# A change to a kernel

A Trainium2 kernel in raw Bass. Each change is traced through the code before it is run; then its result is given, and at the end why.

## The inputs

From the reference program:

~~~python
kernel_name = 'mk_gps_d1_gnn_r32_6e814c'
~~~

The reference program's inputs, by name, type and shape:

~~~text
x: float32 [3125, 256]
src: int32 [50000]
dst: int32 [50000]
L0_gnn_W: float32 [8, 256, 256]
L0_gnn_att_src: float32 [8, 256]
L0_gnn_att_dst: float32 [8, 256]
L0_gnn_bias_gat: float32 [8, 256]
L0_gnn_gate_weights: float32 [8]
L0_gnn_ln_gamma: float32 [256]
L0_gnn_ln_beta: float32 [256]
L0_gnn_Wo: float32 [256, 256]
L0_gnn_bo: float32 [256]
L0_mix_w_norm1: float32 [256]
L0_mix_w_qkv: float32 [256, 768]
L0_mix_w_out: float32 [256, 256]
L0_mix_b_out: float32 [256]
L0_mix_w_norm2: float32 [256]
L0_ffn_gate_w: float32 [256, 16]
L0_ffn_gate_b: float32 [16]
L0_ffn_w1: float32 [16, 256, 512]
L0_ffn_b1: float32 [16, 512]
L0_ffn_w2: float32 [16, 512, 256]
L0_ffn_b2: float32 [16, 256]
L0_ffn_gamma: float32 [256]
L0_ffn_beta: float32 [256]
~~~

## The kernel

This version passes the check below. Parts that the changes do not touch are left out, as marked.

~~~python
from contextlib import ExitStack
import concourse.bass as bass
from concourse import mybir
P = 128
N, D, H = 3125, 256, 8
KD = D // P
NT = -(-N // P)
NP = NT * P
LAST = N - (NT - 1) * P
NE = 50000
CHUNKS = -(-NE // P)
DW = P // H
WINDOWS = -(-N // DW)
STEPS = CHUNKS + WINDOWS - 1
G, HG = 16, 8
GROUPS = -(-STEPS // G)
SJ = -(-(GROUPS * G) // P)
SP_ = SJ * P
ONE, AS = D, D + 1
# ... lines 20 to 27 left out
HD = D // QH
E, F, FK = 16, 512, 512 // P
# ... lines 30 to 37 stand in the diff
I32, U32 = mybir.dt.int32, mybir.dt.uint32
ALU = mybir.AluOpType
ACT = mybir.ActivationFunctionType
AX = mybir.AxisListType
ds = bass.ds
class Count:
    def __init__(self, sem, n=1, base=0):
        self.sem, self.n, self.base = sem, n, base
    def at(self, t, k=None):
        return self.base + t * self.n + (self.n if k is None else k)
    def again(self, tiles):
        return Count(self.sem, self.n, self.at(tiles - 1))
    def then(self, tiles, n=1):
        return Count(self.sem, n, self.at(tiles - 1))
def wait(eng, count, t, k=None):
    v = count.at(t, k)
    if not isinstance(v, int) or v > 0:
        eng.wait_ge(count.sem, v)
def pipeline(eng, n, stages, U=2, extra=2, between=None):
    L = max(lag for lag, _ in stages)
    start = L + extra
    turns = (n - start) // U
    for tau in range(start):
        for lag, stage in stages:
            if 0 <= tau - lag < n:
                t = tau - lag
                stage(t, t % U, t // U)
    if between:
        between()
    with eng.Fori(0, turns) as i:
        for u in range(U):
            for lag, stage in stages:
                t = start + u - lag
                stage(i * U + t, t % U, i + t // U)
    for tau in range(start + turns * U, n + L):
        for lag, stage in stages:
            if 0 <= tau - lag < n:
                t = tau - lag
                stage(t, t % U, t // U)
def tile(T, t, lo, hi):
    return T[:, t, lo:hi] if isinstance(t, int) else T[:, ds(t, 1), lo:hi].rearrange("p t f -> p (t f)")
def col(T, t, n=1):
    return T[:, t * n:t * n + n] if isinstance(t, int) else T[:, ds(t * n, n)]
def row(T, t):
    return T[t * P:(t + 1) * P, :] if isinstance(t, int) else T[ds(t * P, P), :]
def at_row(ap):
    return bass.IndirectOffsetOnAxis(ap=ap, axis=0)
class Line:
    def __init__(self, sem):
        self.sem, self.n = sem, 0
    def on(self, eng):
        self.eng = eng
        return self
    def do(self, ins):
        ins.then_inc(self.sem, 1)
        self.n += 1
        self.eng.wait_ge(self.sem, self.n)
class Loads:
    def __init__(self, sem):
        self.sem, self.n = sem, 0
    def expect(self, n):
        self.n += n
    def wait(self, eng, but=0):
        eng.wait_ge(self.sem, 16 * (self.n - but))
def build(nc, a, out):
    with ExitStack() as top:
        def dram(name, shape, dt=F32):
            return nc.dram_tensor(name, shape, dt, kind="Internal").ap()
        def sb(name, shape, dt=F32, ctx=top):
            return ctx.enter_context(nc.sbuf_tensor(name, shape, dt))
        def ps(ctx, name, shape=(P, 512)):
            return ctx.enter_context(nc.psum_tensor(name, list(shape), F32))
        def sem(name):
# ... lines 111 to 120 stand in the diff
        o += 16 + SJ
        tile_win, dst_no = cst[:, o:o + 2 * NT].rearrange("p (j t) -> p j t", t=NT), cst[:, o + 2 * NT:o + 2 * NT + 1]
# ... lines 123 to 125 left out
        from_end, part_row = cst[:, o:o + E], cst[:, o + E:o + 2 * E]
        o += 2 * E
        minus, same_head = cst[:, o:o + P], cst[:, o + P:o + 2 * P]
# ... lines 129 to 141 stand in the diff
        qT = qT_x2.rearrange("p (k n) -> p k n", k=KD)
# ... lines 143 to 153 left out
        consts = Loads(sem("consts_loaded"))
        moves = Loads(sem("sp_moved"))
        s_gate = sem("s_gate")
# ... lines 157 to 166 left out
        with ExitStack() as ctx:
# ... lines 168 to 222 left out
            with nc.Block() as block:
                @block.sync
                def _(sp):
                    sp.dma_start(cst[:, :], a["cst"][:, :]).then_inc(consts.sem, 16)
# ... lines 227 to 236 left out
                    def store(t, c, r):
                        wait(sp, a_sb, t)
                        sp.sem_inc(s_gate, 1)
                        wait(sp, copied, t)
                        sp.sem_inc(s_gate, 1)
                        sp.dma_start(row(node_rows, t), tile(xna, t, 0, RW)).then_inc(moves.sem, 16)
# ... lines 243 to 375 left out
                def _(dve):
                    line = v_chain.on(dve)
                    dve.memset(eps[:, 0:1], LN_EPS)
                    dve.memset(eps[:, 1:2], RMS_EPS)
                    dve.memset(eps[:, 2:3], 0.0)
# ... lines 381 to 387 stand in the diff
                    dve.wait_ge(ends_ps, 2)
                    for j in range(SJ):
                        line.do(dve.tensor_scalar(junk[:, :], pE[:, 0:C1], step_no[:, j:j + 1], None, ALU.is_lt, ALU.add, accum_out=cs[:, 0, j:j + 1]))
# ... lines 391 to 523 left out
            after = sb("after", [P, P], ctx=ctx)
# ... lines 525 to 543 left out
            mm_ = sb("mm", [P, SJ, P], ctx=ctx)
# ... lines 545 to 572 left out
            lm_in, chain_ps, share, rs_ps = qk_sb.then(NT), a_sb.then(NT, 2), Count(sem("share"), 2), kv_done.then(NT)
# ... lines 574 to 937 left out
                    def store(i):
                        def stage(g):
                            k = 2 * g + i
                            for q in range(PARTS):
                                wait(sp, acced, g, i * HG + (q + 1) * HP)
                                sp.dma_start(agg_rows[k * HG + q * HP:k * HG + (q + 1) * HP, :, :].rearrange("s p f -> p s f"),
                                             acc[:, k % VA, q * HP:(q + 1) * HP, 0:D]).then_inc(s_agg[k % VA], 16)
                        return stage
# ... lines 946 to 967 left out
        y_all = sb("y_all", [P, NT, D], ctx=node_ctx)
        al = sb("al", [P, 2, NT, H], ctx=node_ctx)
        with ExitStack() as ctx:
# ... lines 971 to 977 left out
            md_win = dram("md_win", (2 * P * DW, 2 * H))
# ... lines 979 to 987 stand in the diff
            free_in, zero_in = sem("free_in"), sem("zero_in")
            cleared = sem("b2_in")
            AG = sb("AG", [P, 2, H, D], ctx=ctx)
# ... lines 991 to 994 left out
            gtb = sb("gtb", [P, E], ctx=ctx)
# ... lines 996 to 1007 stand in the diff
            yt = sb("yt", [P, 2, D], ctx=ctx)
            yT = sb("yT", [P, 2, KD, P], ctx=ctx)
            pA = [ps(ctx, f"pa{i}") for i in range(4)]
            pW, pG, pX, pY = ps(ctx, "pW_"), ps(ctx, "pG_"), ps(ctx, "pX_"), ps(ctx, "pY_")
            consts.expect(4 + KD)
            s_AG, s_xo = [sem(f"s_AG{c}") for c in range(2)], [sem(f"s_xo{c}") for c in range(2)]
            lr_in, own_in, agg_in, aT_ps = Count(sem("lr_in")), Count(sem("own_in")), Count(sem("agg_in")), Count(sem("aT_ps"), 4)
            aT_a, aT_v, w_ps = Count(sem("aT_a"), 2), Count(sem("aT_v"), 2), Count(sem("w_ps"))
            nT_ps, nT_sb, g_ps, yT_ps, yT_sb = (Count(sem(n)) for n in ("nT_ps", "nT_sb", "g_ps", "yT_ps", "yT_sb"))
            s_scat = [sem(f"s_scat{c}") for c in range(2)]
            xt = sb("xt", [P, 2, D], ctx=ctx)
# ... lines 1019 to 1025 stand in the diff
            y_sum, y_mom, y_std, y_inv, y_out = y_norm = norm_counts("y")
            def clear(eng, half):
                eng.wait_ge(zero_in, 3)
                eng.wait_ge(free_in, 1)
                for e in range(half, E, 3):
                    first = eng.value_load(free_row[0:1, e:e + 1], min_val=0, max_val=E * PART - P)
                    eng.dma_start(xs_rows[ds(first, P), :], fill_row[:, :]).then_inc(s_scat[0] if half == 2 else cleared, 16)
            with nc.Block() as block:
                @block.sync
                def _(sp):
                    sp.dma_start(wn2[:, :], a["mix_w_norm2"].partition_broadcast(P)).then_inc(consts.sem, 16)
                    sp.wait_ge(s_mdw, 32)
# ... lines 1038 to 1040 left out
                    sp.dma_start(mdg[:, :, :, :], md_win[0:NP, :].rearrange("(t p) (i h) -> p t i h", p=P, h=H)).then_inc(moves.sem, 16)
                    moves.expect(1)
                    for k in range(KD):
                        sp.dma_start(W[:, k, :, :], a["W"][:, k * P:(k + 1) * P, :].rearrange("h p d -> p h d")).then_inc(consts.sem, 16)
# ... lines 1045 to 1071 stand in the diff
                        wait(pool, agg_in, t - 2)
                        pool.sem_inc(s_gate, 1)
                        pool.tensor_copy(lr[:, c:c + 1], col(last_row, t)).then_inc(lr_in.sem, 1)
# ... lines 1075 to 1078 left out
                    def with_bias(t, c, r):
# ... lines 1080 to 1082 left out
                    def with_x(t, c, r):
# ... lines 1084 to 1093 left out
                        pool.sem_inc(s_gate, 1)
                        pool.tensor_tensor(tile(x2, t, 0, D), tile(x2, t, 0, D), xt[:, c, :], ALU.add).then_inc(x_sum.sem, 1)
# ... lines 1096 to 1115 stand in the diff
                @block.scalar
                def _(act):
                    act.activation(ms[:, :], ms[:, :], ACT.Sqrt, bias=eps[:, 1:2]).then_inc(rms_in, 1)
                    act.wait_ge(al_in, 1)
                    act.activation(es[:, 2:4, :, :], es[:, 2:4, :, :], ACT.Exp).then_inc(al_ex, 1)
                    act.wait_ge(al_done, 1)
                    def scaled(t, c, r):
# ... lines 1123 to 1129 left out
                    def own_rows(t, c, r):
# ... lines 1131 to 1141 left out
                    def root(i, counts):
                        def stage(t, c, r):
                            wait(act, counts[1], t)
                            act.activation(st[:, c, i, 7:8], st[:, c, i, 7:8], ACT.Sqrt, bias=eps[:, 0:1]).then_inc(counts[2].sem, 1)
                        return stage
# ... lines 1147 to 1150 left out
                    def copy_y(t, c, r):
# ... lines 1152 to 1154 left out
                    def keep_y(t, c, r):
                        wait(act, y_out, t)
                        act.sem_inc(s_gate, 1)
                        act.activation(tile(y_all, t, 0, D), yt[:, c, :], ACT.Copy).then_inc(y_kept.sem, 1)
                    def move_y(t, c, r):
                        wait(act, y_kept, t)
# ... lines 1161 to 1174 stand in the diff
                    consts.wait(pe)
# ... lines 1176 to 1228 left out
                def _(dve):
                    def neighbours(lo, hi):
                        def stage(t, c, r):
                            if lo == 0:
                                dve.wait_ge(s_AG[c], (r + 1) * 16)
                                wait(dve, own_in, t)
                            for h in range(lo, hi):
                                ins = dve.scalar_tensor_tensor(out=own[:, c, h, :], in0=AG[:, c, h, :], scalar=al[:, 0, t, h:h + 1] if isinstance(t, int) else al[:, 0, ds(t, 1), h:h + 1].rearrange("p t h -> p (t h)"),
                                                               in1=own[:, c, h, :], op0=ALU.mult, op1=ALU.add)
                            if hi == H:
                                ins.then_inc(agg_in.sem, 1)
                        return stage
# ... lines 1241 to 1272 left out
                    def normalise(i, counts):
                        def stage(t, c, r):
                            wait(dve, counts[3], t)
                            if i:
                                wait(dve, yT_ps, t - 2)
                                wait(dve, y_kept, t - 2)
                            dve.tensor_scalar(yt[:, c, :] if i else res[:, c, :], source(i, t, c), st[:, c, i, 6:7], st[:, c, i, 7:8],
                                              ALU.subtract, ALU.mult).then_inc(counts[4].sem, 1)
                        return stage
                    def logits(t, c, r):
                        wait(dve, lg_ps, t)
                        wait(dve, rank_ps, t - 2)
                        dve.tensor_tensor(lgt[:, c, 0, :], pY[:, D:D + E], gtb[:, :], ALU.add).then_inc(lg_in.sem, 1)
                    def top(i):
# ... lines 1287 to 1293 stand in the diff
                                wait(dve, pick_kept, t - 2)
                            wait(dve, picked, t, i)
                            if step == 0:
                                ins = dve.tensor_reduce(value(k), lgt[:, c, k, :], AX.X, ALU.max)
# ... lines 1298 to 1306 stand in the diff
                                wait(dve, rank_ps, t - 1)
                                ins = dve.tensor_tensor(both[:, c, :], one_hot(0), one_hot(1), ALU.add)
                            ins.then_inc(picked.sem, 1)
                        return stage
                    def place(i):
                        def stage(t, c, r):
                            wait(dve, placed, t, i)
                            if i == 0:
                                wait(dve, rank_ps, t)
                                wait(dve, placed, t - 1)
                                ins = dve.tensor_tensor(tk[:, c, 1, :], pY[:, D + E:D + 2 * E], used[:, :], ALU.add)
                            elif i == 1:
                                ins = dve.tensor_tensor(used[:, :], pY[:, D + 2 * E:D + 3 * E], used[:, :], ALU.add)
                            elif i == 2:
                                ins = dve.tensor_tensor(prod2[:, c, :, :], tk[:, c, 1, :].unsqueeze(1).to_broadcast([P, 2, E]),
                                                        pick[:, c, 0:2 * E].rearrange("p (k e) -> p k e", k=2), ALU.mult)
                            elif i == 3:
                                ins = dve.tensor_reduce(pick[:, c, 2 * E:2 * E + 2], prod2[:, c, :, :], AX.X, ALU.add)
                            else:
                                if not isinstance(r, int) or r > 0:
                                    dve.wait_ge(s_scat[c], r * 32)
                                if isinstance(t, int) and t == NT - 1:
                                    ins = dve.scalar_tensor_tensor(out=slot_x[:, c, :], in0=pick[:, c, 2 * E:2 * E + 2], scalar=is_node, in1=spare_row, op0=ALU.mult, op1=ALU.add)
                                else:
# ... lines 1331 to 1336 stand in the diff
                    dve.reciprocal(ms[:, :], ms[:, :]).then_inc(scale_in, 1)
# ... lines 1338 to 1351 left out
                    PICK, L = [(7, top(i)) for i in range(10)], [(8, place(i)) for i in range(5)]
# ... lines 1353 to 1359 stand in the diff
                    dve.sem_inc(free_in, 1)
                    line.do(dve.tensor_tensor(te[:, 0, :], used[:, :], part_row, ALU.subtract))
                    line.do(dve.tensor_scalar(ti[:, :], te[:, 0, :], float(P - 1), None, ALU.add))
                    line.do(dve.tensor_scalar(ti[:, :], ti[:, :], 7, None, ALU.arith_shift_right))
                    line.do(dve.tensor_copy(te[:, 0, :], ti[:, :]))
                    line.do(dve.tensor_tensor_scan(te[:, 1, :], ones[:, 0:E], te[:, 0, :], 0.0, ALU.mult, ALU.add))
# ... lines 1366 to 1381 stand in the diff
        w2 = sb("w2", [P, E, FK, D], ctx=experts_ctx)
# ... lines 1383 to 1386 left out
        def load_weights(eng, e):
            eng.dma_start(w1[:, e, :, :], a["ffn_w1"][e, :, :].rearrange("(k p) f -> p k f", p=P)).then_inc(s_w[e % WS], 16)
            eng.dma_start(w2[:, e, :, :], a["ffn_w2"][e, :, :].rearrange("(k p) f -> p k f", p=P)).then_inc(s_w[e % WS], 16)
# ... lines 1390 to 1414 stand in the diff
                return eng.value_load(expert_of[0:1, j:j + 1] if isinstance(j, int) else expert_of[0:1, ds(j, 1)], min_val=0, max_val=E - 1)
# ... lines 1416 to 1431 stand in the diff
                    load_weights(sp, 0)
                    sp.dma_start(b1[:, :, :], a["ffn_b1"][:, :, :]).then_inc(consts.sem, 16)
# ... lines 1434 to 1446 left out
                    sp.dma_start(gb[:, :], a["ffn_gamma"].partition_broadcast(P)).then_inc(consts.sem, 16)
# ... lines 1448 to 1454 stand in the diff
                    sp.wait_ge(s_out, 16 * NT)
# ... lines 1456 to 1470 stand in the diff
                        e = expert(act, j)
                        wait(act, he_ps, j)
                        wait(act, ye_ps, j - 2)
                        act.sem_inc(s_gate, 1)
                        for f in range(FK):
# ... lines 1476 to 1499 stand in the diff
                        wait(pe, xeT_sb, j)
# ... lines 1501 to 1515 left out
                def _(dve):
# ... lines 1517 to 1520 left out
                    def take_w1(j, c, r):
# ... lines 1522 to 1526 left out
                    def add_b2(j, c, r):
                        if isinstance(j, int) and j == 0:
                            dve.wait_ge(b2_in, b2_from + 16)
                        e = expert(dve, j)
                        wait(dve, ye_ps, j)
# ... lines 1532 to 1591 stand in the diff
    p = np.arange(P)
    same_step = (p[:, None] // DW == np.arange(HG)[None, :]).repeat(H, axis=1)
    same_window = p[:, None] % (P // DW) == p[None, :] // DW
    window_in_tile = (np.arange(2)[None, :, None] * P + p[:, None, None]) // (P // DW) == np.arange(NT)[None, None, :]
    window_in_tile = window_in_tile.reshape(P, 2 * NT)
    parts = [np.eye(P), p[:, None] < p[None, :], np.ones((P, P)), same_window, np.tile(np.arange(16), (P, 1)),
             p[:, None] + P * np.arange(SJ)[None, :], window_in_tile, (p % DW)[:, None], same_step,
# ... lines 1599 to 1605 stand in the diff
    g = {k: np.asarray(v) for k, v in inputs.items()}
    x = np.zeros((NP, D), g["x"].dtype)
# ... lines 1608 to 1621 left out
    a["tile_no"] = np.arange(TILES, dtype=np.float32).reshape(1, -1)
# ... lines 1623 to 1635 left out
~~~

## The check

Each version is built for the chip and then run in the instruction-level simulator with its race detector on. The run must end, and the outputs must be finite and agree with the reference within bounds. A version can fail by a data race, a semaphore race, a deadlock, NaN or inf, wrong values, a read of memory that it has not written, or a refusal by the build. The simulator fills memory that was never written with NaN and refuses most reads of bytes that still belong to an earlier tile.

## Change 1, to the kernel above

~~~diff
--- before.py
+++ after.py
@@ -30,8 +30,8 @@
 TILES = (2 * N + E * (P - 1)) // P
 SLOTS = TILES * P
 PART = NP + P
-REC = 2 * E + 5
-XW = D + 4
+REC = 2 * E + 4
+XW = D + 5
 SPARE = E * PART
 LN_EPS, RMS_EPS, ATT_EPS = 1e-5, 1e-6, 1e-6
 F32 = mybir.dt.float32
@@ -111,10 +111,10 @@
             return top.enter_context(nc.semaphore(name))
         node_rows = dram("node_rows", (NP, RW))
         ad_rows = dram("ad_rows", (NP, H))
-        v_rows = dram("v_rows", (NP + P, D))
+        g_rows = dram("g_rows", (2 * NP + P, D))
         xs_rows = dram("xs_rows", (SPARE + 3 * P, XW))
         agg_rows = dram("agg_rows", (GROUPS * G, P, D))
-        cst = sb("cst", [P, 4 * P + 16 + SJ + 2 * NT + 1 + HG * H + 2 * E + 2 * P + G + 4 + NT + 1])
+        cst = sb("cst", [P, 4 * P + 16 + SJ + 2 * NT + 1 + HG * H + 2 * E + 2 * P + G + 4 + 2 * NT + 1])
         ident, tri, ones, same_win = (cst[:, i * P:(i + 1) * P] for i in range(4))
         o = 4 * P
         iota16, step_no = cst[:, o:o + 16], cst[:, o + 16:o + 16 + SJ]
@@ -129,13 +129,11 @@
         o += 2 * P
         own_step, slot_code = cst[:, o:o + G], cst[:, o + G:o + G + 1]
         is_node, spare_row = cst[:, o + G + 1:o + G + 2], cst[:, o + G + 2:o + G + 4]
-        tok_no = cst[:, o + G + 4:o + G + 5 + NT]
+        place_no = cst[:, o + G + 4:o + G + 5 + 2 * NT]
         eps = sb("eps", [P, 3])
         last_row = sb("last_row", [P, NT], U32)
         last_step = sb("last_step", [P, 2], U32)
-        tok = sb("tok", [P, NT + 1], U32)
         used = sb("used", [P, E])
-        e_code = sb("e_code", [P, TILES])
         expert_of = sb("expert_of", [1, TILES], I32)
         row_of = sb("row_of", [1, TILES], I32)
         qT_x2 = sb("qT_x2", [P, NT * D])
@@ -381,7 +379,6 @@
                     line.do(dve.memset(vv[:, :, :, P:P + 1], 1.0))
                     consts.wait(dve)
                     line.do(dve.tensor_scalar(end_i[:, :], end_i[:, :], 4, None, ALU.arith_shift_right))
-                    line.do(dve.tensor_copy(tok[:, :], tok_no))
                     line.do(dve.tensor_scalar(ends[:, 0, :], end_i[:, :], -1.0, float(WINDOWS - 1), ALU.mult, ALU.add))
                     dve.tensor_tensor(ends[:, 1, :], ends[:, 0, :], ends[:, 2, :], ALU.add).then_inc(end_ready, 1)
                     line.do(dve.tensor_scalar(cs[:, 5, :], step_no, -1.0, None, ALU.add))
@@ -979,9 +976,9 @@
             s_mdw, al_in, al_ex, al_done, scale_in = sem("s_mdw"), sem("al_in"), sem("al_ex"), sem("al_done"), sem("scale_in")
             lr = sb("lr", [P, 2], U32, ctx)
             ti = sb("ti", [P, E], I32, ctx)
-            tj = sb("tj", [P, 2, TILES, E], ctx=ctx)
-            tv = sb("tv", [P, 4, TILES], ctx=ctx)
-            jn = sb("jn", [P, TILES], ctx=ctx)
+            tj = sb("tj", [1, 2, TILES, E], ctx=ctx)
+            tv = sb("tv", [1, 4, TILES], ctx=ctx)
+            jn = sb("jn", [1, TILES], ctx=ctx)
             free_row = sb("free_row", [1, E], I32, ctx)
             fill_row = sb("fill_row", [P, XW], ctx=ctx)
             te = sb("te", [P, 3, E], ctx=ctx)
@@ -996,12 +993,12 @@
             xg = sb("xg", [P, 2, D], ctx=ctx)
             lgt = sb("lgt", [P, 2, 2, E], ctx=ctx)
             tk = sb("tk", [P, 2, 2, E], ctx=ctx)
-            last = sb("last_equal", [P, 2], ctx=ctx)
+            last = sb("last_equal", [P, 2, 2], ctx=ctx)
             both = sb("both", [P, 2, E], ctx=ctx)
             pick = sb("pick", [P, 2, REC], ctx=ctx)
             prod2 = sb("prod2", [P, 2, 2, E], ctx=ctx)
             slot_x = sb("slot_x", [P, 2, 2], U32, ctx)
-            ysc = sb("ysc", [P, 2, XW], ctx=ctx)
+            ysc = sb("ysc", [P, 2, 2, XW], ctx=ctx)
             res = sb("res", [P, 2, D], ctx=ctx)
             st = sb("st", [P, 2, 2, 8], ctx=ctx)
             nT = sb("nT", [P, 2, KD, P], ctx=ctx)
@@ -1019,7 +1016,8 @@
             hw_in = Count(sem("hw_in"))
             s_xt, x_sum = [sem(f"s_xt{c}") for c in range(2)], Count(sem("x_sum"), 4)
             picked, rank_ps, placed, pick_kept, y_moved = Count(sem("picked"), 10), Count(sem("rank_ps")), Count(sem("placed"), 5), Count(sem("pick_kept")), Count(sem("y_moved"))
-            lg_ps, lg_in, xg_in, xo_in, y_kept, tok_in = (Count(sem(n)) for n in ("lg_ps", "lg_in", "xg_in", "xo_in", "y_kept", "tok_in"))
+            lg_ps, lg_in, xg_in, xo_in, y_kept = (Count(sem(n)) for n in ("lg_ps", "lg_in", "xg_in", "xo_in", "y_kept"))
+            tail_in = Count(sem("tail_in"))
             def norm_counts(name):
                 return [Count(sem(name + "_sum")), Count(sem(name + "_mom"), 2), Count(sem(name + "_std")), Count(sem(name + "_inv")), Count(sem(name + "_out"))]
             r_sum, r_mom, r_std, r_inv, r_out = r_norm = norm_counts("res")
@@ -1045,27 +1043,23 @@
                     sp.dma_start(betb[:, :], a["ffn_beta"].partition_broadcast(P)).then_inc(consts.sem, 16)
                     sp.dma_start(gtw[:, :, :], a["ffn_gate_w"].rearrange("(k p) n -> p k n", p=P)).then_inc(consts.sem, 16)
                     sp.dma_start(gtb[:, :], a["ffn_gate_b"].partition_broadcast(P)).then_inc(consts.sem, 16)
-                    sp.dma_start(jn[:, :], a["tile_no"][0, :].partition_broadcast(P)).then_inc(consts.sem, 16)
-                    def store(t, c, r):
-                        wait(sp, y_kept, t)
-                        sp.dma_start(row(v_rows, t), tile(y_all, t, 0, D)).then_inc(s_xo[c], 16)
+                    sp.dma_start(jn[:, :], a["tile_no"][:, :]).then_inc(consts.sem, 16)
                     def load_x(t, c, r):
                         wait(sp, x_sum, t - 2)
                         sp.dma_start(xt[:, c, :], row(a["x"], t)).then_inc(s_xt[c], 16)
                     for c in range(NT // HX):
                         sp.dma_start(x2[:, c * HX:(c + 1) * HX, :], mix_rows[c * HX * P:(c + 1) * HX * P, :].rearrange("(t p) f -> p t f", p=P)).then_inc(s_hx[min(c, 1)], 16)
-                    pipeline(sp, NT, [(0, load_x), (7, store)])
+                    pipeline(sp, NT, [(0, load_x)])
                     clear(sp, 0)
                     sp.dma_start(xs_rows[SPARE:SPARE + P, :], fill_row[:, :]).then_inc(cleared, 16)
-                    sp.dma_start(v_rows[NP:NP + P, :], fill_row[:, 0:D]).then_inc(cleared, 16)
-                    for c in range(2):
-                        sp.wait_ge(s_xo[c], 16 * len(range(c, NT, 2)))
-                    sp.wait_ge(cleared, 16 * (E - len(range(2, E, 3)) + 2))
+                    sp.wait_ge(cleared, 16 * (E - len(range(2, E, 3)) + 1))
                 @block.gpsimd
                 def _(pool):
                     pool.memset(fill_row[:, 0:D], 0.0).then_inc(zero_in, 1)
                     pool.memset(fill_row[:, D + 1:XW], 0.0).then_inc(zero_in, 1)
-                    pool.tensor_copy(fill_row[:, D:D + 1].bitcast(U32), tok[:, NT:NT + 1]).then_inc(zero_in, 1)
+                    pool.tensor_copy(fill_row[:, D:D + 1].bitcast(U32), place_no[:, 2 * NT:2 * NT + 1]).then_inc(zero_in, 1)
+                    pool.memset(ysc[:, :, 0, D + 1:D + 2], 1.0)
+                    pool.memset(ysc[:, :, 1, D + 1:D + 2], 0.0)
                     for j in range(2):
                         pool.indirect_dma_start(mdw[:, j, :], None, md_rows.rearrange("(s d) m -> s (d m)", d=DW), at_row(last_step[:, j:j + 1])).then_inc(s_mdw, 16)
                     def gather(t, c, r):
@@ -1096,20 +1090,15 @@
                     def with_beta(t, c, r):
                         wait(pool, y_out, t)
                         pool.tensor_tensor(tile(x2, t, 0, D), tile(x2, t, 0, D), betb[:, :], ALU.add).then_inc(xo_in.sem, 1)
-                    def with_token(t, c, r):
-                        if not isinstance(r, int) or r > 0:
-                            pool.wait_ge(s_scat[c], r * 32)
-                        pool.sem_inc(s_gate, 1)
-                        pool.tensor_copy(ysc[:, c, D:D + 1].bitcast(U32), col(tok, t)).then_inc(tok_in.sem, 1)
                     def scatter(t, c, r):
                         wait(pool, placed, t)
                         wait(pool, y_moved, t)
+                        wait(pool, tail_in, t)
                         wait(pool, pick_kept, t)
-                        wait(pool, tok_in, t)
                         pool.sem_inc(s_gate, 1)
                         for k in range(2):
-                            pool.indirect_dma_start(xs_rows[:, :], at_row(slot_x[:, c, k:k + 1]), ysc[:, c, :], None).then_inc(s_scat[c], 16)
-                    pipeline(pool, NT, [(0, gather), (2, with_x), (3, with_bias), (6, with_beta), (7, with_token), (8, scatter)])
+                            pool.indirect_dma_start(xs_rows[:, :], at_row(slot_x[:, c, k:k + 1]), ysc[:, c, k, :], None).then_inc(s_scat[c], 16)
+                    pipeline(pool, NT, [(0, gather), (2, with_x), (3, with_bias), (6, with_beta), (9, scatter)])
                     clear(pool, 2)
                     for c in range(2):
                         pool.wait_ge(s_scat[c], 32 * len(range(c, NT, 2)) + (1 - c) * 16 * len(range(2, E, 3)))
@@ -1161,14 +1150,17 @@
                         if not isinstance(r, int) or r > 0:
                             act.wait_ge(s_scat[c], r * 32)
                         act.sem_inc(s_gate, 1)
-                        act.activation(ysc[:, c, 0:D], tile(y_all, t, 0, D), ACT.Copy).then_inc(y_moved.sem, 1)
-                    def keep_pick(t, c, r):
+                        for k in range(2):
+                            ins = act.activation(ysc[:, c, k, 0:D], tile(y_all, t, 0, D), ACT.Copy)
+                        ins.then_inc(y_moved.sem, 1)
+                    def keep_values(t, c, r):
                         wait(act, picked, t)
                         if not isinstance(r, int) or r > 0:
                             act.wait_ge(s_scat[c], r * 32)
                         act.sem_inc(s_gate, 1)
-                        act.activation(ysc[:, c, D + 1:XW], pick[:, c, 2 * E + 2:REC], ACT.Copy).then_inc(pick_kept.sem, 1)
-                    pipeline(act, NT, [(8, keep_pick), (4, root(0, r_norm)), (5, root(1, y_norm)), (2, copy_a), (4, copy_n), (5, keep_y), (5, copy_y), (2, scaled), (0, own_rows), (7, move_y)])
+                        act.activation(ysc[:, c, :, D + 2:D + 4], pick[:, c, 2 * E + 2:REC].unsqueeze(1).to_broadcast([P, 2, 2]), ACT.Copy)
+                        act.activation(ysc[:, c, :, D + 4], pick[:, c, 2 * E + 2:2 * E + 3].to_broadcast([P, 2]), ACT.Copy, scale=-1.0).then_inc(pick_kept.sem, 1)
+                    pipeline(act, NT, [(8, keep_values), (4, root(0, r_norm)), (5, root(1, y_norm)), (2, copy_a), (4, copy_n), (5, keep_y), (5, copy_y), (2, scaled), (0, own_rows), (8, move_y)])
                     clear(act, 1)
                 @block.tensor
                 def _(pe):
@@ -1287,7 +1279,6 @@
                         def stage(t, c, r):
                             one_hot = lambda k: pick[:, c, k * E:(k + 1) * E]
                             value = lambda k: pick[:, c, 2 * E + 2 + k:2 * E + 3 + k]
-                            last_of = lambda k: last[:, c:c + 1] if k else pick[:, c, REC - 1:REC]
                             k, step = divmod(i, 5)
                             if i == 0:
                                 wait(dve, lg_in, t)
@@ -1298,9 +1289,9 @@
                             elif step == 1:
                                 ins = dve.scalar_tensor_tensor(out=tk[:, c, 0, :], in0=lgt[:, c, k, :], scalar=value(k), in1=from_end, op0=ALU.is_equal, op1=ALU.mult)
                             elif step == 2:
-                                ins = dve.tensor_reduce(last_of(k), tk[:, c, 0, :], AX.X, ALU.max)
+                                ins = dve.tensor_reduce(last[:, c, k:k + 1], tk[:, c, 0, :], AX.X, ALU.max)
                             elif step == 3:
-                                ins = dve.tensor_scalar(one_hot(k), from_end, last_of(k), None, ALU.is_equal)
+                                ins = dve.tensor_scalar(one_hot(k), from_end, last[:, c, k:k + 1], None, ALU.is_equal)
                             elif k == 0:
                                 ins = dve.scalar_tensor_tensor(out=lgt[:, c, 1, :], in0=one_hot(0), scalar=-3e38, in1=lgt[:, c, 0, :], op0=ALU.mult, op1=ALU.add)
                             else:
@@ -1331,6 +1322,10 @@
                                     ins = dve.tensor_scalar(slot_x[:, c, :], pick[:, c, 2 * E:2 * E + 2], 0.0, None, ALU.add)
                             ins.then_inc(placed.sem, 1)
                         return stage
+                    def own_place(t, c, r):
+                        if not isinstance(r, int) or r > 0:
+                            dve.wait_ge(s_scat[c], r * 32)
+                        dve.tensor_scalar(ysc[:, c, :, D].bitcast(U32), col(place_no, t, 2), 0.0, None, ALU.add).then_inc(tail_in.sem, 1)
                     line = v_chain.on(dve)
                     line.do(dve.tensor_copy(used[:, :], part_row))
                     dve.wait_ge(rms_in, 1)
@@ -1353,7 +1348,7 @@
                     pipeline(dve, NT, [(4, residual), (5, node_out), (4, stats(0, r_norm)), (6, logits), L[0], (5, stats(1, y_norm)), L[1], PICK[0],
                                        (4, moments(0, r_norm)), L[2], (5, moments(1, y_norm)), PICK[1], (1, neighbours(0, 1)), PICK[2], (1, neighbours(1, 2)), L[3],
                                        (4, inverse(0, r_norm)), PICK[3], (5, inverse(1, y_norm)), (1, neighbours(2, 3)), (4, normalise(0, r_norm)), PICK[4],
-                                       (5, normalise(1, y_norm)), L[4], (2, copy_a), PICK[5], (1, neighbours(3, 4)), PICK[6], (1, neighbours(4, 5)), PICK[7],
+                                       (5, normalise(1, y_norm)), L[4], (2, copy_a), (8, own_place), PICK[5], (1, neighbours(3, 4)), PICK[6], (1, neighbours(4, 5)), PICK[7],
                                        (1, neighbours(5, 6)), PICK[8], (1, neighbours(6, 7)), PICK[9], (1, neighbours(7, H))])
                     wait(dve, placed, NT - 1)
                     line.do(dve.tensor_copy(free_row[:, :], used[0:1, :]))
@@ -1366,16 +1361,15 @@
                     line.do(dve.tensor_tensor(te[:, 2, :], te[:, 1, :], te[:, 0, :], ALU.subtract))
                     line.do(dve.tensor_scalar(te[:, 2, :], te[:, 2, :], float(P), None, ALU.mult))
                     line.do(dve.tensor_tensor(te[:, 2, :], te[:, 2, :], part_row, ALU.subtract))
-                    line.do(dve.tensor_tensor(tj[:, 0, :, :], te[:, 1, :].unsqueeze(1).to_broadcast([P, TILES, E]), jn[:, :].unsqueeze(2).to_broadcast([P, TILES, E]), ALU.is_le))
-                    line.do(dve.tensor_tensor(tj[:, 1, :, :], tj[:, 0, :, :], te[:, 0, :].unsqueeze(1).to_broadcast([P, TILES, E]), ALU.mult))
+                    line.do(dve.tensor_tensor(tj[:, 0, :, :], te[0:1, 1, :].unsqueeze(1).to_broadcast([1, TILES, E]), jn[:, :].unsqueeze(2).to_broadcast([1, TILES, E]), ALU.is_le))
+                    line.do(dve.tensor_tensor(tj[:, 1, :, :], tj[:, 0, :, :], te[0:1, 0, :].unsqueeze(1).to_broadcast([1, TILES, E]), ALU.mult))
                     line.do(dve.tensor_reduce(tv[:, 0:2, :], tj[:, :, :, :], AX.X, ALU.add))
-                    line.do(dve.tensor_scalar(expert_of[:, :], tv[0:1, 0, :], float(E - 1), None, ALU.min))
+                    line.do(dve.tensor_scalar(expert_of[:, :], tv[:, 0, :], float(E - 1), None, ALU.min))
                     line.do(dve.tensor_tensor(tv[:, 1, :], jn[:, :], tv[:, 1, :], ALU.subtract))
                     line.do(dve.tensor_scalar(tv[:, 2, :], tv[:, 0, :], float(E), float(P), ALU.is_lt, ALU.mult))
                     line.do(dve.tensor_tensor(tv[:, 1, :], tv[:, 1, :], tv[:, 2, :], ALU.mult))
                     line.do(dve.tensor_scalar(tv[:, 3, :], tv[:, 0, :], float(PART), None, ALU.mult))
-                    line.do(dve.tensor_tensor(row_of[:, :], tv[0:1, 1, :], tv[0:1, 3, :], ALU.add))
-                    line.do(dve.tensor_scalar(e_code[:, :], tv[:, 0, :], -1.0, float(E), ALU.mult, ALU.add))
+                    line.do(dve.tensor_tensor(row_of[:, :], tv[:, 1, :], tv[:, 3, :], ALU.add))
         node_ctx.close()
         experts_ctx = ExitStack()
         w1 = sb("w1", [P, E, KD, F], ctx=experts_ctx)
@@ -1390,25 +1384,24 @@
         with ExitStack() as ctx:
             U = 6
             S3 = 3
-            TS = 6
-            xe = sb("xe", [P, S3, XW], ctx=ctx)
+            XS = 6
+            xe = sb("xe", [P, XS, XW], ctx=ctx)
             xeT = sb("xeT", [P, 2, KD, P], ctx=ctx)
             w1e = sb("w1e", [P, S3, KD, F], ctx=ctx)
             hT = sb("hT", [P, 2, FK, P], ctx=ctx)
             ye = sb("ye", [P, 2, D], ctx=ctx)
             yw = sb("yw", [P, 2, D], ctx=ctx)
-            tail = sb("tail", [P, TS, XW - D], ctx=ctx)
-            wt = sb("wt", [P, TS, 4], ctx=ctx)
+            wt = sb("wt", [P, XS, 4], ctx=ctx)
             pX = [ps(ctx, f"pXe{c}") for c in range(2)]
             pH = [ps(ctx, f"pHe{c}") for c in range(2)]
             pY = [ps(ctx, f"pYe{c}") for c in range(2)]
-            s_xe = [sem(f"s_xe{c}") for c in range(S3)]
+            s_xe = [sem(f"s_xe{c}") for c in range(XS)]
             s_ye = [sem(f"s_ye{c}") for c in range(2)]
             w_ready = sem("w_ready")
             xeT_ps, xeT_sb = xT_ps.again(NT), xT_sb.again(NT)
             w1_in, he_ps = Count(sem("w1_in")), Count(sem("he_ps"))
             he_sb, ye_ps, ye_sb = (Count(sem(n)) for n in ("he_sb", "ye_ps", "ye_sb"))
-            tail_in, share_ex, wt_in, yw_in = lg_in.again(NT), r_std.again(NT), picked.then(NT, 4), r_inv.again(NT)
+            own_y, yw_in, share_ex, wt_in = xg_in.again(NT), r_inv.again(NT), r_std.again(NT), picked.then(NT, 2)
             def nth(c, r, slots):
                 return r * (U // slots) + c // slots
             def expert(eng, j):
@@ -1416,16 +1409,16 @@
             def of_expert(T, e, k):
                 return T[:, ds(e, 1), k, :].rearrange("p e n -> p (e n)")
             VG = 5
-            v = w1[:, :, :, :].rearrange("p e k f -> p (e k f)")[:, 0:NT * D].rearrange("p (t f) -> p t f", f=D)
+            g = w1[:, :, :, :].rearrange("p e k f -> p (e k f)")[:, 0:NT * 2 * D].rearrange("p (t k f) -> p t k f", k=2, f=D)
             o = w2[:, :, :, :].rearrange("p e k f -> p (e k f)")[:, 0:NT * D].rearrange("p (t f) -> p t f", f=D)
             sf = sb("sf", [P, NT, 8], ctx=ctx)
             gb = sb("gb", [P, D], ctx=ctx)
             s_v = [sem(f"s_v{i}") for i in range(NT // VG)]
             consts.expect(2)
             b2_in = s_xo[0]
-            b2_from = 16 * len(range(0, NT, 2))
+            b2_from = 0
             s_out = sem("s_out")
-            v_sum, v_mom, v_sd, v_inv, o_half, o_in = (c.again(NT) for c in (r_sum, y_sum, y_std, y_inv, r_out, y_out))
+            v_in, v_sum, v_mom, v_sd, v_inv, o_half, o_in = (c.again(NT) for c in (lg_in, r_sum, y_sum, y_std, y_inv, r_out, y_out))
             with nc.Block() as block:
                 @block.sync
                 def _(sp):
@@ -1448,7 +1441,7 @@
                     for c in range(2):
                         sp.wait_ge(s_ye[c], 16 * (TILES // 2))
                     for t in range(NT):
-                        sp.dma_start(v[:, t, :], row(v_rows, t)).then_inc(s_v[t // VG], 16)
+                        sp.dma_start(g[:, t, :, :], g_rows[0:2 * NP, :].rearrange("(k t p) f -> t p k f", k=2, p=P)[t, :, :, :]).then_inc(s_v[t // VG], 16)
                     for t in range(NT):
                         wait(sp, o_in, t)
                         sp.dma_start(row(out, t), o[:, t, :]).then_inc(s_out, 16)
@@ -1456,15 +1449,17 @@
                 @block.scalar
                 def _(act):
                     def load(j, c, r):
-                        wait(act, xeT_ps, j - S3)
-                        wait(act, tail_in, j - S3)
+                        wait(act, xeT_ps, j - XS)
+                        if not isinstance(j, int) or j >= XS:
+                            act.wait_ge(s_ye[c % 2], nth(c, r, 2) * 16 - 32)
+                        act.sem_inc(s_gate, 1)
                         first = act.value_load(row_of[0:1, j:j + 1] if isinstance(j, int) else row_of[0:1, ds(j, 1)], min_val=0, max_val=SPARE)
-                        act.dma_start(xe[:, c % S3, :], xs_rows[ds(first, P), :]).then_inc(s_xe[c % S3], 16)
+                        act.dma_start(xe[:, c, :], xs_rows[ds(first, P), :]).then_inc(s_xe[c], 16)
                     def second_share(j, c, r):
-                        wait(act, tail_in, j)
-                        wait(act, wt_in, j - TS)
+                        act.wait_ge(s_xe[c], (nth(c, r, XS) + 1) * 16)
+                        wait(act, yw_in, j - XS)
                         act.sem_inc(s_gate, 1)
-                        act.activation(wt[:, c, 0:1], tail[:, c, 1:2], ACT.Exp, scale=-1.0, bias=tail[:, c, 2:3]).then_inc(share_ex.sem, 1)
+                        act.activation(wt[:, c, 0:2], xe[:, c, D + 2:D + 4], ACT.Exp, bias=xe[:, c, D + 4:XW], accum_out=wt[:, c, 2:3]).then_inc(share_ex.sem, 1)
                     def relu(j, c, r):
                         if isinstance(j, int) and j == 0:
                             consts.wait(act, 1)
@@ -1476,24 +1471,17 @@
                             ins = act.activation(hT[:, c % 2, f, :], pH[c % 2][:, f * P:(f + 1) * P], ACT.Relu,
                                                  bias=b1[:, ds(e, 1), f:f + 1].rearrange("p e f -> p (e f)"))
                         ins.then_inc(he_sb.sem, 1)
-                    def weighted(j, c, r):
-                        wait(act, ye_sb, j)
-                        wait(act, wt_in, j)
-                        if not isinstance(j, int) or j >= 2:
-                            act.wait_ge(s_ye[c % 2], nth(c, r, 2) * 16)
-                        act.sem_inc(s_gate, 1)
-                        act.activation(yw[:, c % 2, :], ye[:, c % 2, :], ACT.Copy, scale=wt[:, c, 3:4]).then_inc(yw_in.sem, 1)
-                    pipeline(act, TILES, [(0, load), (2, second_share), (2, relu), (3, weighted)], U, S3)
-                    for g in range(NT // VG):
-                        wait(act, v_mom, (g + 1) * VG - 1)
-                        act.activation(sf[:, g * VG:(g + 1) * VG, 7], sf[:, g * VG:(g + 1) * VG, 7], ACT.Sqrt, bias=eps[:, 0:1]).then_inc(v_sd.sem, 1)
+                    pipeline(act, TILES, [(0, load), (2, relu), (1, second_share)], U, S3)
+                    for i in range(NT // VG):
+                        wait(act, v_mom, (i + 1) * VG - 1)
+                        act.activation(sf[:, i * VG:(i + 1) * VG, 7], sf[:, i * VG:(i + 1) * VG, 7], ACT.Sqrt, bias=eps[:, 0:1]).then_inc(v_sd.sem, 1)
                 @block.tensor
                 def _(pe):
                     def turn(j, c, r):
-                        pe.wait_ge(s_xe[c % S3], (nth(c, r, S3) + 1) * 16)
+                        pe.wait_ge(s_xe[c], (nth(c, r, XS) + 1) * 16)
                         wait(pe, xeT_sb, j - 2)
                         for k in range(KD):
-                            mm = pe.transpose(pX[c % 2][:, k * P:(k + 1) * P], xe[:, c % S3, k * P:(k + 1) * P], ident)
+                            mm = pe.transpose(pX[c % 2][:, k * P:(k + 1) * P], xe[:, c, k * P:(k + 1) * P], ident)
                         mm.then_inc(xeT_ps.sem, 1)
                     def hidden(j, c, r):
                         wait(pe, w1_in, j)
@@ -1532,60 +1520,58 @@
                         wait(dve, yw_in, j - 2)
                         dve.sem_inc(s_gate, 1)
                         dve.tensor_tensor(ye[:, c % 2, :], pY[c % 2][:, 0:D], b2[:, ds(e, 1), :].rearrange("p e n -> p (e n)"), ALU.add).then_inc(ye_sb.sem, 1)
-                    def share_sum(j, c, r):
+                    def share_inverse(j, c, r):
                         wait(dve, share_ex, j)
-                        dve.tensor_scalar(wt[:, c, 1:2], wt[:, c, 0:1], 1.0, None, ALU.add).then_inc(wt_in.sem, 1)
-                    def own_share(j, c, r):
-                        code = e_code[:, j:j + 1] if isinstance(j, int) else e_code[:, ds(j, 1)]
-                        dve.scalar_tensor_tensor(out=wt[:, c, 2:3], in0=tail[:, c, 3:4], scalar=code, in1=wt[:, c, 0:1], op0=ALU.is_equal, op1=ALU.max).then_inc(wt_in.sem, 1)
-                    def share_inverse(j, c, r):
+                        dve.reciprocal(wt[:, c, 2:3], wt[:, c, 2:3]).then_inc(wt_in.sem, 1)
+                    def share(j, c, r):
                         wait(dve, wt_in, j, 1)
                         dve.sem_inc(s_gate, 1)
-                        dve.reciprocal(wt[:, c, 1:2], wt[:, c, 1:2]).then_inc(wt_in.sem, 1)
-                    def weight(j, c, r):
-                        wait(dve, wt_in, j, 3)
+                        dve.scalar_tensor_tensor(out=wt[:, c, 3:4], in0=wt[:, c, 1:2], scalar=xe[:, c, D + 1:D + 2], in1=wt[:, c, 2:3], op0=ALU.max, op1=ALU.mult).then_inc(wt_in.sem, 1)
+                    def weighted(j, c, r):
+                        wait(dve, ye_sb, j)
+                        wait(dve, own_y, j)
+                        wait(dve, wt_in, j)
+                        if not isinstance(j, int) or j >= 2:
+                            dve.wait_ge(s_ye[c % 2], nth(c, r, 2) * 16)
                         dve.sem_inc(s_gate, 1)
-                        dve.tensor_tensor(wt[:, c, 3:4], wt[:, c, 1:2], wt[:, c, 2:3], ALU.mult).then_inc(wt_in.sem, 1)
-                    pipeline(dve, TILES, [(2, share_sum), (2, own_share), (1, copy_x), (2, share_inverse), (0, take_w1), (2, weight), (3, add_b2)], U, S3)
+                        dve.scalar_tensor_tensor(out=yw[:, c % 2, :], in0=ye[:, c % 2, :], scalar=wt[:, c, 3:4], in1=xe[:, c, 0:D], op0=ALU.mult, op1=ALU.add).then_inc(yw_in.sem, 1)
+                    pipeline(dve, TILES, [(1, share_inverse), (1, copy_x), (1, share), (3, add_b2), (0, take_w1), (3, weighted)], U, S3)
                     consts.wait(dve)
                     wait(dve, xo_in, NT - 1)
-                    for g in range(NT // VG + 1):
-                        if g < NT // VG:
-                            dve.wait_ge(s_v[g], 16 * VG)
-                            for t in range(g * VG, (g + 1) * VG):
-                                dve.bn_stats(sf[:, t, 0:6], v[:, t, :]).then_inc(v_sum.sem, 1)
-                        if g:
-                            wait(dve, v_sd, g - 1)
-                            s = slice((g - 1) * VG, g * VG)
+                    for i in range(NT // VG + 1):
+                        if i < NT // VG:
+                            for t in range(i * VG, (i + 1) * VG):
+                                wait(dve, v_in, t)
+                                dve.bn_stats(sf[:, t, 0:6], g[:, t, 0, :]).then_inc(v_sum.sem, 1)
+                        if i:
+                            s = slice((i - 1) * VG, i * VG)
+                            wait(dve, v_sd, i - 1)
                             dve.reciprocal(sf[:, s, 7], sf[:, s, 7]).then_inc(v_inv.sem, 1)
                             for t in range(s.start, s.stop):
-                                wait(dve, v_mom, t)
-                                dve.scalar_tensor_tensor(out=o[:, t, :], in0=v[:, t, :], scalar=sf[:, t, 6:7], in1=gb[:, :], op0=ALU.subtract, op1=ALU.mult).then_inc(o_half.sem, 1)
-                        if g < NT // VG:
-                            for t in range(g * VG, (g + 1) * VG):
+                                dve.scalar_tensor_tensor(out=o[:, t, :], in0=g[:, t, 0, :], scalar=sf[:, t, 6:7], in1=gb[:, :], op0=ALU.subtract, op1=ALU.mult).then_inc(o_half.sem, 1)
+                        if i < NT // VG:
+                            for t in range(i * VG, (i + 1) * VG):
                                 wait(dve, v_sum, t)
                                 dve.bn_aggr(sf[:, t, 6:8], sf[:, t, 0:6]).then_inc(v_mom.sem, 1)
-                        if g:
-                            wait(dve, v_inv, g - 1)
+                        if i:
+                            wait(dve, v_inv, i - 1)
                             for t in range(s.start, s.stop):
                                 wait(dve, o_half, t)
                                 dve.scalar_tensor_tensor(out=o[:, t, :], in0=o[:, t, :], scalar=sf[:, t, 7:8], in1=tile(x2, t, 0, D), op0=ALU.mult, op1=ALU.add).then_inc(o_in.sem, 1)
                 @block.gpsimd
                 def _(pool):
-                    def keep_tail(j, c, r):
-                        pool.wait_ge(s_xe[c % S3], (nth(c, r, S3) + 1) * 16)
-                        wait(pool, wt_in, j - TS)
+                    def with_own(j, c, r):
+                        wait(pool, xeT_ps, j)
                         pool.sem_inc(s_gate, 1)
-                        pool.tensor_copy(tail[:, c, :].bitcast(U32), xe[:, c % S3, D:XW].bitcast(U32)).then_inc(tail_in.sem, 1)
-                    def add_to_token(j, c, r):
-                        if not isinstance(j, int) or j > 0:
-                            pool.wait_ge(s_ye[(c + 1) % 2], nth(c + 1, r, 2) * 16)
+                        pool.tensor_scalar(xe[:, c, 0:D], xe[:, c, 0:D], xe[:, c, D + 1:D + 2], None, ALU.mult).then_inc(own_y.sem, 1)
+                    def to_token(j, c, r):
                         wait(pool, yw_in, j)
                         pool.sem_inc(s_gate, 1)
-                        pool.indirect_dma_start(v_rows[:, :], at_row(tail[:, c, 0:1].bitcast(U32)), yw[:, c % 2, :], None, compute_op=ALU.add).then_inc(s_ye[c % 2], 16)
-                    pipeline(pool, TILES, [(1, keep_tail), (3, add_to_token)], U, S3)
-                    for c in range(2):
-                        pool.wait_ge(s_ye[c], 16 * (TILES // 2))
+                        pool.indirect_dma_start(g_rows[:, :], at_row(xe[:, c, D:D + 1].bitcast(U32)), yw[:, c % 2, :], None).then_inc(s_ye[c % 2], 16)
+                    pipeline(pool, TILES, [(1, with_own), (3, to_token)], U, S3)
+                    for t in range(NT):
+                        pool.wait_ge(s_v[t // VG], 16 * VG)
+                        pool.tensor_tensor(g[:, t, 0, :], g[:, t, 0, :], g[:, t, 1, :], ALU.add).then_inc(v_in.sem, 1)
         experts_ctx.close()
 def constants():
     import numpy as np
@@ -1599,7 +1585,7 @@
              np.tile(E - np.arange(E), (P, 1)), np.tile(PART * np.arange(E), (P, 1)),
              -np.eye(P), p[:, None] % H == p[None, :] % H, p[:, None] // H == np.arange(G)[None, :], (p // H + 1 + 2 * DW)[:, None],
              (p < LAST)[:, None], np.where(p[:, None] < LAST, 0, SPARE + P + p[:, None] + P * np.arange(2)[None, :]),
-             p[:, None] + P * np.arange(NT + 1)[None, :]]
+             (p[:, None, None] + P * np.arange(NT)[None, :, None] + NP * np.arange(2)[None, None, :]).reshape(P, 2 * NT), 2 * NP + p[:, None]]
     return np.concatenate([np.asarray(x, np.float32) for x in parts], axis=1)
 def lay_out(inputs):
     import numpy as np
~~~

### Trace

1. The diff in order.
 - REC 37→36; XW 260→261.
 - `v_rows` (NP+P rows) becomes `g_rows` (2*NP+P rows).
 - `cst` widens; `tok_no` becomes `place_no` (2*NT+1 columns); `tok` and `e_code` go.
 - `tj`, `tv`, `jn` shrink to one partition; `last` and `ysc` gain a k axis.
 - `tok_in` gives way to `tail_in`.
 - SP loses `store` into `v_rows` and the `s_xo` waits; `cleared` target changes.
 - Pool sets the flag column of `ysc` and scatters one record per k; ACT `move_y` and `keep_values` write both k; DVE gains `own_place`.
 - Expert stage: `xe` has 6 slots, `tail` goes, `with_own` and `weighted` combine rows, and `to_token` scatters without accumulation.
 - Ending: `g` lies over `w1`, Pool adds its two halves, DVE normalises.

2. Sizes: N=3125, NT=25, NP=3200, LAST=53, TILES=(6250+2032)//128=64. Record columns: place at D, flag at D+1, values at D+2 and D+3, negated first value at D+4; XW=D+5 fits. `pick` values sit at 2E+2 and 2E+3, and REC=2E+4 fits. `g` takes 25*2*256=12800 words of `w1`'s 16*2*512=16384, so it fits. `jn` reads `a["tile_no"][:, :]`, laid out as one row, which matches.

3. Do the `ysc` flag memsets reach the scatter, as they carry no increment? Later Pool instructions do carry one (`lr_in`, `x_sum`), and the scatter at lag 9 waits on `placed`, downstream of them. The bytes are disjoint from columns 0:D, D and D+2:XW. The waits inside the gather are left out. No fault is shown here.

4. `ysc` slot reuse: `move_y`, `keep_values` and `own_place` each wait `s_scat[c]` for r*32. For t=2, c=0, r=1 that is 32, both k DMAs of tile 0. For t=24, r=12 it is 384. The `clear` increments on `s_scat[0]` follow the last scatter on Pool, so no wait can be met early.

5. `cleared`: `clear` halves 0 and 1 give 6+5=11 and SP adds one for SPARE, total 12; the wait is 16*(16-5+1)=192. It agrees. `b2_from=0` fits the removed `s_xo[0]` increments as far as printed.

6. Weights: `exp([v0,v1]-v0)` gives [1,e] and accum 1+e. `share` takes max(e,flag)/(1+e): flag 1 gives 1/(1+e), flag 0 gives e/(1+e). `with_own` multiplies y by the flag, so y enters once. Adding `g` halves gives y plus both weighted outputs. The arithmetic is right.

7. Slots of `xe`: `nth(c,r,XS)`=r, so `s_xe[c]` waits (r+1)*16. Load 6 (c=0, r=1) waits `s_ye[0]` at 3*16-32=16, scatter 0 complete. ACT's largest lag is 2, so its loop starts at t=5: r=0, c=5 gives 2*16-32=0, harmless. Load 63 (c=3, r=10) waits (31-2)*16=464 on `s_ye[1]`, 29 scatters, the 29th being tile 57. `weighted` of j waits for scatter j-2, so one scatter per semaphore is in flight. This closes both reuse and shared increments.

8. Can the new order deadlock? At turn τ DVE's `share_inverse(τ-1)` needs ACT's `second_share(τ-1)`, behind `relu(τ-2)`. That needs `copy_x(τ-2)` and `take_w1(τ-2)`, both from earlier DVE turns. Load τ needs scatter τ-6, whose `weighted` ran at DVE turn τ-3. No cycle appears in the printed lines. `wt_in` base+2j+1 matches its two increments per tile.

9. The removed `pool.wait_ge(s_ye[(c + 1) % 2], ...)` used to serialise scatters. Do scatters j and j+1 now overlap in bytes? Real places p+128t+NP*k are unique. Filler rows all carry 2*NP+p, so two tiles with filler, such as consecutive unused tiles reading SPARE, write the same `g_rows` rows. `weighted` of j+1 waits only for the other parity, so j and j+1 are unordered. The DMA page of the Trainium skill states that nothing orders DMAs across the 16 engines except a completion semaphore. This is a possible race on rows that are never read.

10. Who writes `g_rows` before the final load `g_rows[0:2 * NP, :]...[t, :, :, :]`? Only `to_token`. Formerly SP's `store` wrote all NT tiles of `y_all` into `v_rows`, pad rows included; that block is removed. For t=24, the load reads rows 3072..3199 and 6272..6399. A place is written only if its record is found in a tile of `xs_rows`.

11. For t=24 and p≥53, `is_node` is 0 and `spare_row` is SPARE+P+p+P*k, so `slot_x` puts those 150 records at SPARE+128 or later. Tiles start at `row_of`: used tiles lie in expert regions, and unused ones give tv1*0 + E*PART = SPARE, reading SPARE..SPARE+127. `first` is capped at `max_val=SPARE`. So the spare records, carrying places 3125..3199 and 6325..6399, are never loaded as a tile.

12. Could something else fill those 150 rows? Filler goes to 2*NP+p, that is 6400 onward. The clears write `xs_rows`; the old `v_rows` fill is gone, and it too covered only the dummy rows. `g_rows` is a new name, so the unchanged lines left out cannot write it. The rows stay unwritten on every schedule.

13. Consequence at t=24: the DMA reads unwritten rows, filled with NaN by the simulator, for `g[53:128, 24, :, :]`. Pool's `tensor_tensor(g[:, t, 0, :], ..., ALU.add)` covers all 128 partitions. `row(out, t)` stores all 128 rows. Rows 0..52 are unaffected, since lanes are separate.

14. Ranking: the NaN in the padding rows of the last tile is certain on every schedule. The filler-row overlap is only possible and depends on concurrency and on how indirect destinations are tracked. The forecast is a failure by NaN, from the unwritten `g_rows` rows of the last tile.

Verdict before the run: it produces NaN or inf (chance of passing: 9 in 100).

### Result

The version failed with a data race.

~~~text
RaceCondition: Single-core race (core 0)
WRITE(g_rows) without proper synchronization with prior op WRITE(g_rows) that updates s_ye0 to 16, but this WRITE only waited on s_ye0 >= 0. Both are SDMA packets (numbered per (queue, engine) ring, over the whole run, in the order their producers registered them): prior is packet #486 on SWDGE queue 0 (qPoolDynamic) engine 1; current is packet #487 on SWDGE queue 0 (qPoolDynamic) engine 0: different SDMA engines of one queue, and nothing but a waited semaphore orders packets across engines. Remedy: wait the earlier DMA's semaphore before issuing the later one, or keep every packet of one dest [cut]
Prior Instruction I-35447 :  PL DMACopy out=[dt.float32@g_rows_set:[[256, 6528], [1, 256]]] in=[dt.float32@yw_set:[[512, 128], [1, 256]], dt.uint32@xe_set+256:[[1566, 128], [1, 1]], R[Pool_last_index_35445]] queue=qPoolDynamic mode=Copy oob_is_err=True cce_op=AluOpType.bypass single_packet=False ant_dge_precooked=False  update:S[s_ye0]+=16
Current Instruction I-35455 :  PL DMACopy out=[dt.float32@g_rows_set:[[256, 6528], [1, 256]]] in=[dt.float32@yw_set+256:[[512, 128], [1, 256]], dt.uint32@xe_set+517:[[1566, 128], [1, 1]], R[Pool_last_index_35453]] queue=qPoolDynamic mode=Copy oob_is_err=True cce_op=AluOpType.bypass single_packet=False ant_dge_precooked=False  update:S[s_ye1]+=16
~~~

## Trying a fix

Step 9 found it: I-35447 and I-35455, packets #486 and #487, are the scatters of tiles 0 and 1 from `xe` slots 0 and 1; the latter waited only for `s_ye0` >= 0. Restoring the other-parity wait serialises shared filler rows. Padding rows from steps 10 to 13 receive zeros.

~~~diff
--- before.py
+++ after.py
@@ -1053,5 +1053,7 @@
                     clear(sp, 0)
                     sp.dma_start(xs_rows[SPARE:SPARE + P, :], fill_row[:, :]).then_inc(cleared, 16)
-                    sp.wait_ge(cleared, 16 * (E - len(range(2, E, 3)) + 1))
+                    for k in range(2):
+                        sp.dma_start(g_rows[k * NP + N:(k + 1) * NP, :], fill_row[0:NP - N, 0:D]).then_inc(cleared, 16)
+                    sp.wait_ge(cleared, 16 * (E - len(range(2, E, 3)) + 3))
                 @block.gpsimd
                 def _(pool):
@@ -1566,4 +1568,6 @@
                         pool.tensor_scalar(xe[:, c, 0:D], xe[:, c, 0:D], xe[:, c, D + 1:D + 2], None, ALU.mult).then_inc(own_y.sem, 1)
                     def to_token(j, c, r):
+                        if not isinstance(j, int) or j > 0:
+                            pool.wait_ge(s_ye[(c + 1) % 2], nth(c + 1, r, 2) * 16)
                         wait(pool, yw_in, j)
                         pool.sem_inc(s_gate, 1)
~~~

Tile j now waits for every scatter of the other parity before it, while `weighted` already covers its own parity, so all scatters are ordered and no cycle arises. The two zero fills touch only padding rows and raise the `cleared` target from 192 to 224. No space is added. The residual risk is a later fault in the expert stage or ending that the race hid, or an unseen use of `cleared`. Chance of passing: 82 in 100.

The patched version passed the check.

The run confirms that the patched version, which was not run on a chip, passes. The restored wait cures the race but gives up the overlap of neighbouring scatters that the change allowed, also for full tiles, which share no row. Distinct filler places in place of the one `2 * NP + p[:, None]` per partition would not be enough alone, because all unused tiles read the same 128 rows from SPARE on; this was not run. The two zero fills were not tested alone, so their need is not proven.

## Why change 1 failed

The rule comes from the DMA page of the Trainium skill: only a waited completion semaphore orders DMAs across engines. Before the change, a wait for the other parity's `s_ye` stood ahead of each scatter and ordered neighbours; `weighted` waits only for its own parity.

Real places p+128t+3200k are unique, and each is carried by one record, so a row that two tiles both write is a filler row. The message prints the destination as all 6528 rows of `g_rows`, and the expert counts are not printed, so it does not show which such row tiles 0 and 1 share.

On a chip the collision stays in rows 6400 and up, which `g_rows[0:2 * NP, :]` never loads, so by the code this race alone harms no output.

The trace in hindsight. Step 9 found the race, and step 14 misranked it: "The filler-row overlap is only possible". The rows were not counted. 64 tiles hold 8192 rows against 6250 records, so 1942 filler rows share 128 places and repeats are certain. Whether neighbouring tiles share one depends on the expert counts, but step 9 already named consecutive unused tiles.

Step 14 also ignored program order. The scatters run before the final `g_rows` load, because SP waits for all `s_ye` counts first. A race there is met before any NaN in the tail. That a row is never read does not excuse it to the race detector.

The second fault, unwritten padding rows read at t=24 (steps 10 to 13), agrees with the printed lines, but no run showed it: the race stopped the failing version first, and the patched version fills those rows with zeros before the scatters.

The other counts checked (192, 464, 12800 words) hold.

To carry over. When a change drops the wait between successive indirect scatters, count the destinations that repeat across tiles, dummy rows included. Then rank a resulting race by where it stands in program order, even if nothing reads those rows.
